# A change to a kernel

A Trainium2 kernel in raw Bass. Each change is traced through the code before it is run; then its result is given, and at the end why.

## The inputs

From the reference program:

~~~python
kernel_name = 'mk_adj_seq_d1_adj_512_18ca49'
_drawn_inputs = setup_inputs
def setup_inputs(seed: int = 0):
    np.random.seed(seed)
    _w = jnp.asarray
    def _rec_inputs():
        import jax
        import jax.numpy as jnp
        _gk = jax.random.key(seed)
        x = -0.0005207 + 1.001 * jax.random.normal(jax.random.fold_in(_gk, 1), (8192, 512), jnp.float32)
        _a = jax.random.bernoulli(jax.random.fold_in(_gk, 2), 0.00195312, (8192, 8192))
        adj = _a.astype(jnp.int32)
        return x, adj
    x, adj = _rec_inputs()
    def _L0_gnn_setup():
        import jax, jax.numpy as jnp
        import numpy as np
        N, DIM = (4096, 512)
        F_OUT = DIM // 8
        HID = int(DIM * 2.0)
        ALPHA = 0.2
        MASK_VAL = -9000000000000000.0
        def _layernorm(x, g, b, eps=1e-05):
            mu = x.mean(-1, keepdims=True)
            var = ((x - mu) ** 2).mean(-1, keepdims=True)
            return (x - mu) * jax.lax.rsqrt(var + eps) * g + b
        key = jax.random.key(seed)
        ks = jax.random.split(key, 8)
        x = jax.random.normal(ks[0], (N, DIM), jnp.float32)
        adj = jax.random.randint(ks[1], (N, N), 0, 2, jnp.int32)
        W = jax.random.normal(ks[2], (DIM, F_OUT), jnp.float32) * 0.1
        a = jax.random.normal(ks[3], (2 * F_OUT, 1), jnp.float32) * 0.1
        fc_w = jax.random.normal(ks[4], (DIM, F_OUT), jnp.float32) * 0.1
        fc_b = jnp.zeros((DIM,), jnp.float32)
        ln1_g = jnp.ones((DIM,), jnp.float32)
        ln1_b = jnp.zeros((DIM,), jnp.float32)
        ln2_g = jnp.ones((DIM,), jnp.float32)
        ln2_b = jnp.zeros((DIM,), jnp.float32)
        fc1_w = jax.random.normal(ks[5], (HID, DIM), jnp.float32) * 0.05
        fc1_b = jnp.zeros((HID,), jnp.float32)
        fc2_w = jax.random.normal(ks[6], (DIM, HID), jnp.float32) * 0.05
        fc2_b = jnp.zeros((DIM,), jnp.float32)
        return dict(x=x, adj=adj, W=W, a=a, fc_w=fc_w, fc_b=fc_b, ln1_g=ln1_g, ln1_b=ln1_b, ln2_g=ln2_g, ln2_b=ln2_b, fc1_w=fc1_w, fc1_b=fc1_b, fc2_w=fc2_w, fc2_b=fc2_b)
    _L0_gnn_all = _L0_gnn_setup()
    _L0_gnn_in = {k: v for k, v in _L0_gnn_all.items() if k in ('W', 'a', 'fc_w', 'fc_b', 'ln1_g', 'ln1_b', 'ln2_g', 'ln2_b', 'fc1_w', 'fc1_b', 'fc2_w', 'fc2_b', )}
    del _L0_gnn_all
    return {
        "x": x,
        "adj": adj,
        "L0_gnn_W": _L0_gnn_in["W"],
        "L0_gnn_a": _L0_gnn_in["a"],
        "L0_gnn_fc_w": _L0_gnn_in["fc_w"],
        "L0_gnn_fc_b": _L0_gnn_in["fc_b"],
        "L0_gnn_ln1_g": _L0_gnn_in["ln1_g"],
        "L0_gnn_ln1_b": _L0_gnn_in["ln1_b"],
        "L0_gnn_ln2_g": _L0_gnn_in["ln2_g"],
        "L0_gnn_ln2_b": _L0_gnn_in["ln2_b"],
        "L0_gnn_fc1_w": _L0_gnn_in["fc1_w"],
        "L0_gnn_fc1_b": _L0_gnn_in["fc1_b"],
        "L0_gnn_fc2_w": _L0_gnn_in["fc2_w"],
        "L0_gnn_fc2_b": _L0_gnn_in["fc2_b"],
    }
def setup_inputs(seed=0):
    import zlib
    import numpy as np
    out = dict(_drawn_inputs(seed))
    spreads = {'L0_gnn_fc_b': (0.0, 0.1),
     'L0_gnn_ln1_g': (1.0, 0.2),
     'L0_gnn_ln1_b': (0.0, 0.1),
     'L0_gnn_ln2_g': (1.0, 0.2),
     'L0_gnn_ln2_b': (0.0, 0.1),
     'L0_gnn_fc1_b': (0.0, 0.1),
     'L0_gnn_fc2_b': (0.0, 0.1)}
    factors = {}
    for name, (base, spread) in spreads.items():
        noise = np.random.default_rng([zlib.crc32(name.encode()), seed]).standard_normal(out[name].shape)
        drawn = base * np.exp(spread * noise) if base else spread * noise
        out[name] = jnp.asarray(drawn.astype(out[name].dtype))
    for name, factor in factors.items():
        out[name] = (out[name] * factor).astype(out[name].dtype)
    return out
~~~

## The kernel

This version passes the check below. Parts that the changes do not touch are left out, as marked.

~~~python
from contextlib import ExitStack
import concourse.bass as bass
from concourse import mybir
F32 = mybir.dt.float32
F32R = mybir.dt.float32r
BF16 = mybir.dt.bfloat16
I32 = mybir.dt.int32
I8 = mybir.dt.int8
U8 = mybir.dt.uint8
U32 = mybir.dt.uint32
FP8 = mybir.dt.float8e4
ALU = mybir.AluOpType
ACT = mybir.ActivationFunctionType
AX_X = mybir.AxisListType.X
RMAX = bass.bass_isa.ReduceOp.max
P = 128
Q = 32
SLOPE = 0.2
EPS = 1e-5
HEADROOM = 48.0
EDGE_BYTE = 0x40
EDGE_WORD = 0x40404040
class Steps:
    def __init__(self, eng, sem, before):
        self.eng, self.sem, self.n = eng, sem, before
    def did(self, ins):
        ins.then_inc(self.sem, 1)
        self.n = self.n + 1
    def wait(self):
        self.eng.wait_ge(self.sem, self.n)
def gat_layer(nc, x, adj, columns, fc_wT, fc_b, fc1_wT, fc2_wT, fc2_b, out):
    N, D = x.shape
    F = fc_wT.shape[0]
    HID = fc1_wT.shape[1]
    KC = D // P
    HC = HID // P
    C1 = F + 1
    PART = 3 * C1
    NB = N // 512
    SUB = 4
    NBL = 16
    STG = 4
    QC = N // 4
    NT = N // P
    RING = 2
    EARLY = 14
    STOCK = 20
    EARLY_AFTER = {6: 0, 14: 1}
    EARLY_BYTES = {7: 0, 15: 1}
    EARLY_TURN = {8: 0, 14: 1}
    EARLY_SIGNS = {11: 0, 12: 1, 13: 2, 14: 3}
    BYTES = 2
    WARM = 40
    CR = 4
    W1_ORDER = (0, 2, 4, 6, 1, 3, 5, 7)
    SPLIT_AT = ((), (), (0,), (2, 4), (6,), (1, 3), (8,), (5, 9), (7, 10), (11,), (12,), (13,), (14,), (15,))
    SPLIT_ORDER = [c for at in SPLIT_AT for c in at]
    def splits(j):
        return SPLIT_AT[j] if 0 <= j < len(SPLIT_AT) else ()
    def act_chunks(n, b):
        return range(1 if n and b in (3, 4, 5) else 2, 4)
    EV = 14
    assert D == 512 and F == 64 and HID == 1024 and N == 8192
    s_dram = nc.dram_tensor("f_src_rows", [1, N], F32).ap()
    with ExitStack() as ctx:
        def sb(name, shape, dt):
            return ctx.enter_context(nc.sbuf_tensor(name, shape, dt))
        def sem(name):
            return ctx.enter_context(nc.semaphore(name))
        with ExitStack() as prep:
            whs = prep.enter_context(nc.sbuf_tensor("whs", [P, NT, F], F32))
            adj_more = prep.enter_context(nc.sbuf_tensor("adj_more", [P, 4, 2048], I32))
            xT = prep.enter_context(nc.sbuf_tensor("xT", [P, 4, 512], F32))
            fcs = prep.enter_context(nc.sbuf_tensor("fcs", [P, D], F32))
        with ExitStack() as staged:
            staged.enter_context(nc.sbuf_tensor("below_staged", [P, 12288], F32))
            adj_last = staged.enter_context(nc.sbuf_tensor("adj_last", [P, 4, 2048], I32))
        with ExitStack() as raw:
            raw.enter_context(nc.sbuf_tensor("below_raw", [P, 8192], F32))
            w2_raw = raw.enter_context(nc.sbuf_tensor("w2_raw", [P, HC, D], F32))
            w1_raw = raw.enter_context(nc.sbuf_tensor("w1_raw", [P, KC, HID], F32))
# ... lines 82 to 122 left out
        acc = ctx.enter_context(nc.psum_tensor("acc", [P, SUB, 512], F32))
        rowp = ctx.enter_context(nc.psum_tensor("rowp", [P, 2, 512], F32))
        turn = ctx.enter_context(nc.psum_tensor("turn", [P, 2, 512], F32))
# ... lines 126 to 132 left out
        def w_of(j):
            return w1_raw[:, j // 2, 512 * (j % 2):512 * (j % 2) + 512] if j < 8 else w2_raw[:, j - 8, :]
# ... lines 135 to 146 left out
        def adj_landed(q):
            if q >= STOCK or EARLY <= q < EARLY + RING:
                return piece_landed[q % RING], 64 * (1 if q < STOCK else (q - STOCK) // RING + 2)
            return early_landed[q if q < EARLY else q - RING], 64
# ... lines 151 to 183 left out
        xT_ready = sem("xT_ready")
        wh_done = sem("wh_done")
        wh_ready = sem("wh_ready")
        table_step = sem("table_step")
        s_stored = sem("s_stored")
# ... lines 189 to 230 left out
        w_low = sem("w_low")
# ... lines 232 to 235 left out
        def _(sp):
            def load_xin(b, u, quarters=(0, 2, 1, 3)):
                for q in quarters:
                    sp.dma_start(xin[u][Q * q:Q * q + Q, :],
                                 x[bass.ds(QC * q + P * b, P), :].rearrange("(p k) d -> p (k d)", k=4))\
                      .then_inc(xin_landed[u], 16)
            def adj_quarters(n, i, qs):
                for q in qs:
                    col = QC * q + 512 * (i // SUB)
                    yield q, adj[bass.ds(n * 512 + (i % SUB) * P, P), col:col + 512].rearrange("(g r) c -> r g c", r=Q)
            def load_piece(n, i, quarters=(0, 1)):
                at = adj_at(16 * n + i)
                for q, rows in adj_quarters(n, i, quarters):
                    sp.dma_start(at[Q * q:Q * q + Q, :].rearrange("r (g c) -> r g c", g=4), rows)\
                      .then_inc(adj_landed(16 * n + i)[0], 16)
            def load_early(q):
                load_piece(q // 16, q % 16, (0, 2, 1, 3))
            def load_srows(n):
                sp.dma_start(srows[:, n % 2, :], s_dram[0:1, bass.ds(n * 512, 512)].to_broadcast([P, 512]))\
                  .then_inc(srow_landed, 16)
            def s_rows_of(q, b0, b1):
                return s_dram[0:1, QC * q + P * b0:QC * q + P * b1].rearrange("a (b p k) -> (a p) b k", p=Q, k=4), \
                    s_tab[Q * q:Q * q + Q, 4 * b0:4 * b1].rearrange("p (b k) -> p b k", k=4)
            def load_w(j):
                src = fc1_wT[P * (j // 2):P * (j // 2) + P, 512 * (j % 2):512 * (j % 2) + 512] if j < 8 \
                    else fc2_wT[P * (j - 8):P * (j - 8) + P, :]
                sp.dma_start(w_of(j), src).then_inc(w_landed[j], 16)
            def load_x(m, p):
                sp.dma_start(xnext[:, :, :],
                             x[bass.ds(m * 512 + p * 256, 256), :].rearrange("(t p) d -> p t d", p=P))\
                  .then_inc(x_landed, 16)
            sp.dma_start(cst[:], columns).then_inc(const_landed, 16)
            for u in range(4):
                load_xin(u, u, (0, 1))
            for i, v in enumerate((fc_b, fc2_b)):
                sp.dma_start(biases[:, i, :], v.to_broadcast([P, D])).then_inc(late_landed, 16)
            for h in range(2):
                sp.dma_start(fcs[F * h:F * h + F, :], fc_wT).then_inc(late_landed, 16)
            for b in range(4, NBL):
                sp.wait_ge(x_turned, 4 * b - 12)
                load_xin(b, b % 4)
                if b in EARLY_AFTER:
                    load_early(EARLY_AFTER[b])
                if b == 8:
                    sp.wait_ge(wh_ready, 4)
                    sp.dma_start(*s_rows_of(0, 0, 4)).then_inc(first_s_stored, 16)
                if b == 10:
                    sp.wait_ge(first_s_stored, 16)
                    load_srows(0)
            for i in range(2, 7):
                load_early(i)
            for i in range(7, 12):
                load_early(i)
            sp.wait_ge(wh_ready, NBL)
            for q in range(4):
                sp.dma_start(*s_rows_of(q, 0 if q else 4, 16)).then_inc(s_stored, 16)
            for i in range(12, EARLY + RING):
                load_early(i)
            sp.wait_ge(s_stored, 64)
            sp.dma_start(snat, s_dram.rearrange("a (t p) -> (a t) p", p=P)).then_inc(s_landed, 16)
            sp.wait_ge(bytes_ready, 8)
            for q in (16, 17):
                load_early(q)
            sp.wait_ge(mask_step, 2)
            load_srows(1)
            sp.wait_ge(bytes_ready, 12)
            for q in (18, 19):
                load_early(q)
            sp.wait_ge(bytes_ready, 14)
            for c in W1_ORDER:
                load_w(c)
            for q in (20, 21):
                sp.wait_ge(bytes_ready, q - 5)
                load_piece(1, q - 16)
            load_x(0, 0)
            def store(m, p):
                sp.dma_start(out[bass.ds(m * 512 + p * 256, 256), :].rearrange("(t p) d -> p t d", p=P),
                             xrows[:, 2 * p:2 * p + 2, :]).then_inc(stored[p], 16)
            def ahead(n, j, last=False):
                if not (last and j >= 8 or 16 * n + j + 8 < STOCK + RING):
                    due = 16 * n + (j + 9 - RING)
                    sp.wait_ge(bytes_ready, due)
                    load_piece(n + (j + 8) // 16, (j + 8) % 16)
                if j == 4 and n and not last:
                    made = 32 * n + 2
                    sp.wait_ge(mask_step, made)
                    load_srows(n + 1)
            for j in range(14, 16):
                ahead(0, j)
            def iteration(n, first=False, last=False):
                for j in range(16):
                    ahead(n, j, last)
                    if first and j < 8:
                        load_w(8 + j)
                    if j == 2 and not first:
                        due = 2 * n - 3
                        sp.wait_ge(out_added, due)
                        store(n - 2, 0)
                    if j == 6:
                        due = 4 * n - 2
                        sp.wait_ge(x1_done, due)
                        load_x(n - 1, 1)
                    if j == 10 and not first:
                        due = 2 * n - 2
                        sp.wait_ge(out_added, due)
                        store(n - 2, 1)
                    if j == 13:
                        due = 4 * n
                        sp.wait_ge(x1_done, due)
                        load_x(n, 0)
# ... lines 346 to 362 left out
        def _(pool):
# ... lines 364 to 369 left out
            def inverse_of(b, s, used):
                pool.wait_ge(stats_done, b + 1)
                if used:
                    pool.wait_ge(wh_ready, b - 1)
                pool.tensor_tensor(rstd[:, s, :], mv[:, s, :, 1], eps[:], ALU.add).then_inc(var_step, 1)
                pool.wait_ge(var_step, b + 1)
                pool.tensor_tensor(rstd[:, s, :], rstd[:, s, :], mhalf[:], ALU.pow).then_inc(rstd_ready, 1)
# ... lines 377 to 383 left out
            def layer_norm(m, p):
                for t in range(2):
                    h = 2 * p + t
                    pool.wait_ge(aggr_done, 4 * m + (h + 1))
                    pool.tensor_tensor(rstd2[:, t:t + 1], mv2[:, t, 1:2], eps[:, 0:1], ALU.add).then_inc(var2_step, 1)
                    pool.wait_ge(var2_step, 4 * m + (h + 1))
                    pool.tensor_tensor(rstd2[:, t:t + 1], rstd2[:, t:t + 1], mhalf[:, 0:1], ALU.pow)\
                        .then_inc(rstd2_ready, 1)
# ... lines 392 to 395 left out
        def _(act):
            def load_xin(b, u):
                for q in (2, 3):
                    act.dma_start(xin[u][Q * q:Q * q + Q, :],
                                  x[bass.ds(QC * q + P * b, P), :].rearrange("(p k) d -> p (k d)", k=4))\
                       .then_inc(xin_landed[u], 16)
            def adj_quarters(n, i, qs):
                for q in qs:
                    col = QC * q + 512 * (i // SUB)
                    yield q, adj[bass.ds(n * 512 + (i % SUB) * P, P), col:col + 512].rearrange("(g r) c -> r g c", r=Q)
            def load_piece(n, i):
                at = adj_at(16 * n + i)
                for q, rows in adj_quarters(n, i, (2, 3)):
                    act.dma_start(at[Q * q:Q * q + Q, :].rearrange("r (g c) -> r g c", g=4), rows)\
                       .then_inc(adj_landed(16 * n + i)[0], 16)
# ... lines 411 to 414 left out
            def move_xT(b, k):
                act.wait_ge(x_turned, 4 * b + (k + 1))
                act.activation(xT[:, k, :], turn[:, k % 2, :], ACT.Copy).then_inc(xT_ready, 1)
            def early_bytes(i, part, parts):
                if not part:
                    act.wait_ge(*adj_landed(i))
                    if i >= BYTES:
                        act.wait_ge(turned, i + 1 - BYTES)
                cols = slice(2048 // parts * part, 2048 // parts * (part + 1))
                done = act.activation(byte_ring[:, i % BYTES, cols].bitcast(I8), adj_at(i)[:, cols], ACT.Sign,
                                      scale=-1.0, bias=0.5)
                if part == parts - 1:
                    done.then_inc(bytes_ready, 1)
            def early_sign(b, k):
                if b == 0 and k == 2:
                    act.wait_ge(srow_landed, 16)
                if k == 2:
                    act.wait_ge(wh_ready, b + 1)
                done = act.activation(sbi[:, b, :, k], srows[:, 0, :], ACT.Sign, bias=d_tab[:, 4 * b + k:4 * b + k + 1])
                if k == 3:
                    done.then_inc(act_signs, 1)
            def piece(b):
                for k in range(4):
                    if b == 0 and k == 3:
                        act.wait_ge(prep_sums, 1)
                    move_xT(b, k)
                    if b in EARLY_BYTES:
                        early_bytes(EARLY_BYTES[b], k, 4)
                    if b in EARLY_SIGNS and k in (1, 3):
                        early_sign(EARLY_SIGNS[b], 2 + k // 2)
# ... lines 445 to 450 left out
            act.activation(u_tab[:, :, 1], d_tab, ACT.Exp, scale=SLOPE, bias=dmax[:, 3:4]).then_inc(exps_done, 1)
            def parts(st, ts=(0, 1)):
                for t in ts:
                    for v in range(2):
                        act.wait_ge(uv_rest, 6 * st + 2 * t + v + 1)
                        c = PART * v + C1 * t
                        act.activation(uv[:, 16 * st:16 * st + 16, c:c + C1], uf[v], ACT.Copy).then_inc(uv_part, 1)
            def load_next(n, i, last=False):
                if not (last and i + RING >= 16):
                    done = 16 * n + (i + 1)
                    act.wait_ge(bytes_ready, done)
                    load_piece(n + (i + RING) // 16, (i + RING) % 16)
            def to_bytes(n, i):
                act.wait_ge(*adj_landed(16 * n + i))
                act.wait_ge(turned, 16 * n + (i + 1 - BYTES))
                act.activation(byte_ring[:, i % BYTES, :].bitcast(I8), adj_at(16 * n + i), ACT.Sign, scale=-1.0, bias=0.5)\
                   .then_inc(bytes_ready, 1)
            def take_signs(n, b):
                if b == 0:
                    act.wait_ge(srow_landed, 16 * n + 16)
                if not (16 * n + b < CR):
                    act.wait_ge(masks_used, 16 * n + (b + 1 - CR))
                for k in act_chunks(n, b):
                    last = act.activation(sbi[:, b % CR, :, k], srows[:, n % 2, :], ACT.Sign,
                                          bias=d_tab[:, 4 * b + k:4 * b + k + 1])
                last.then_inc(act_signs, 1)
# ... lines 477 to 480 left out
            def split_high(j):
                act.wait_ge(w_landed[j], 16)
                if j < 8:
                    act.activation(w1h[:, j // 2, 512 * (j % 2):512 * (j % 2) + 512], w_of(j), ACT.Copy,
                                   scale=lnc[:, 2, j // 2:j // 2 + 1]).then_inc(w_high, 1)
                else:
                    act.activation(w2h[:, j - 8, :], w_of(j), ACT.Copy).then_inc(w_high, 1)
            def move_hT(m, of=turn[:, 1, :]):
                act.wait_ge(h_turned, m + 1)
                act.activation(hT[:], of, ACT.Copy).then_inc(hT_ready, 1)
            def move_h2(m, p, t, of=turn[:, 1, :]):
                act.wait_ge(h2_turned, 4 * m + (2 * p + t + 1))
                act.activation(h2h[:, p, :, P * t:P * t + P], of.rearrange("p (c i) -> p c i", c=KC), ACT.Copy)\
                   .then_inc(h2h_ready, 1)
            def gelu(m, p, h, of=turn[:, 0, :]):
                act.wait_ge(fc1_done, 16 * m + (8 * p + h + 1))
                act.activation(m_f[:, h % 2, :], of[:, 0:256], ACT.Gelu, bias=c1[:, h:h + 1])
                act.activation(m_h[:, h % 2, :], of[:, 0:256], ACT.Gelu, bias=c1[:, h:h + 1])\
                   .then_inc(gelu_done, 1)
            def gelu_of_slot(n, j, halves):
                if j < 8 and halves > 1:
                    gelu(n - 2, 1, j)
                if j >= 8 and halves > 0:
                    gelu(n - 1, 0, j - 8)
            def chain(m, j):
                if j == 4:
                    move_hT(m)
                if j in (7, 8):
                    move_h2(m, 0, j - 7)
                if j in (14, 15):
                    move_h2(m, 1, j - 14)
            def slot(n, j, halves=2, last=False):
                if j >= 1:
                    gelu_of_slot(n, j - 1, halves)
                if halves:
                    chain(n - 1, j)
                if not (last and j >= 13 or n == 0 and j < 1):
                    take_signs(n + (j + 3) // 16, (j + 3) % 16)
                if n == 0 and j in (9, 10):
                    act.wait_ge(bytes_ready, j + 6)
                    load_piece(1, j - 5)
                if not (last and j >= 11 or 16 * n + j + 5 < STOCK):
                    load_next(n + (j + 5) // 16, (j + 5) % 16, last)
                if not (last and j >= 10):
                    to_bytes(n + (j + 6) // 16, (j + 6) % 16)
                if j == 15:
                    gelu_of_slot(n, 15, halves)
            for j in range(16):
                slot(0, j, halves=0)
                if j in (3, 5, 7, 9):
                    parts(2 + j // 6, ((j // 2 + 1) % 2,))
                if j == 10:
                    act.wait_ge(table_step, 9)
                    act.activation(ab_tab[:], ab_tab[:], ACT.Exp).then_inc(exps_done, 1)
                    act.activation(rstd[:, 0, :], mhalf[:], ACT.Gelu)
            for j in range(16):
                slot(1, j, halves=1)
                for c in splits(j):
                    split_high(c)
                if j == 7:
                    act.wait_ge(c1_ready, 1)
            for n in range(2, NB - 1):
                for j in range(16):
                    slot(n, j)
            for j in range(16):
                slot(NB - 1, j, last=True)
            m = NB - 1
            for j in range(8):
                if j == 3:
                    move_hT(m, of=acc[:, 3, :])
                if j >= 6:
                    move_h2(m, 0, j - 6, of=acc[:, 2 + j % 2, :])
# ... lines 553 to 560 left out
        def _(pe):
            def turn_x(b, u, k):
                for c in range(KC):
                    at = 512 * k + P * c
                    mm = pe.transpose(turn[:, k % 2, P * c:P * c + P], xin[u][:, at:at + P], ident[:])
                mm.then_inc(x_turned, 1)
            def weight_sums():
                pe.wait_ge(prep_step, 6)
                for c in range(KC):
                    mm = pe.matmul(rowp[:, 0, 0:66], b1rep[:, c, :], wx[:, c, :], start=(c == 0), stop=(c == KC - 1))
                mm.then_inc(prep_sums, 1)
                pe.wait_ge(prep_step, 11)
                for c in range(KC):
                    mm = pe.matmul(rowp[:, 1, 0:66], ones[:], wx[:, c, :], start=(c == 0), stop=(c == KC - 1))
                mm.then_inc(prep_sums, 1)
            def project_x(b, u, k):
                pe.wait_ge(xT_ready, 4 * b + (k + 1))
                for c in range(KC):
                    mm = pe.matmul(rowp[:, u % 2, 66 * k:66 * k + 66], xT[:, k, P * c:P * c + P], wx[:, c, :],
                                   start=(k == 0 and c == 0), stop=(c == KC - 1), skip_group_check=True)
                if k == 3:
                    mm.then_inc(wh_done, 1)
            def piece(b, u, landed):
                pe.wait_ge(xin_landed[u], landed)
                for k in range(4):
# ... lines 586 to 592 left out
                    if k == 0:
                        pe.wait_ge(wh_ready, b - 1)
            pe.wait_ge(const_made, 2)
            for i in range(WARM):
# ... lines 597 to 613 left out
            project_x(NBL - 1, 3, 3)
            pe.wait_ge(wh_ready, NBL)
            for g in range(8):
                mm = pe.matmul(turn[:, 1, :], ones[:], whs[:, 8 * g:8 * g + 8, :].rearrange("p t f -> p (t f)"),
                               start=(g == 0), stop=(g == 7))
            mm.then_inc(wsum_done, 1)
            def attend(n, b):
                pe.wait_ge(mask_step, 32 * n + (2 * b + 2))
                if n == 0:
                    pe.wait_ge(uv_rest, 6 * (b // 4) + 6)
                for s in range(SUB):
                    if b == 0 and not (n == 0):
                        pe.wait_ge(evac_step, EV * n + (s + 1 - EV))
                    for k in range(4):
                        c = 4 * b + k
                        pe.matmul(acc[:, s, 0:PART], eb[:, (b // 4) % 2, b % 4, P * s:P * s + P, k], uv[:, c, 0:PART],
                                  start=(c == 0), stop=(c == NT - 1), skip_group_check=True)
                        mm = pe.matmul(acc[:, s, PART:2 * PART], sbm[:, b % CR, P * s:P * s + P, k],
                                       uv[:, c, PART:2 * PART], start=False, stop=(c == NT - 1), skip_group_check=True)
                mm.then_inc(masks_used, 1)
            def turn_h(m, to=turn[:, 1, :]):
                pe.wait_ge(evac_step, EV * m + EV)
                if not (m == 0):
                    pe.wait_ge(h2l_ready, 4 * m)
                for s in range(SUB):
                    mm = pe.transpose(to[:, P * s:P * s + P], hcat[:, s, :].bitcast(F32), ident[:])
                mm.then_inc(h_turned, 1)
            def fc(m, p, t, to=turn[:, 1, :]):
                if p == 0 and t == 0:
                    pe.wait_ge(hT_ready, m + 1)
                if p == 1 and t == 0:
                    pe.wait_ge(h2l_ready, 4 * m + 2)
                if t:
                    pe.wait_ge(x1_done, 4 * m + (2 * p + 1))
                rows = hT[:, P * (2 * p + t):P * (2 * p + t) + P]
                pe.matmul(to, rows, fch[:], start=True, stop=False)
                pe.matmul(to, rows, fcl[:], start=False, stop=True).then_inc(fc_done, 1)
            def turn_h2(m, p, t, to=turn[:, 1, :]):
                pe.wait_ge(xhat2_ready, 4 * m + (2 * p + t + 1))
                if t == 0:
                    pe.wait_ge(x1_done, 4 * m + (2 * p + 2))
                else:
                    pe.wait_ge(h2l_ready, 4 * m + (2 * p + 1))
                for c in range(KC):
                    mm = pe.transpose(to[:, P * c:P * c + P], xhat[:, t, P * c:P * c + P], ident[:])
                mm.then_inc(h2_turned, 1)
            def fc1(m, p, h, to=turn[:, 0, :], free=0):
                if h == 0:
                    pe.wait_ge(h2l_ready, 4 * m + (2 * p + 2))
                if not (m == 0 and p == 0 and h == 0):
                    pe.wait_ge(gelu_done, 16 * m + (8 * p + h - free))
                for c in range(KC):
                    w, wl = w1h[:, c, P * h:P * h + P], w1l[:, c, P * h:P * h + P]
                    pe.matmul(to[:, 0:256], w, h2h[:, p, c, :], start=(c == 0), stop=False)
                    pe.matmul(to[:, 0:256], w, h2l[:, p, c, :], start=False, stop=False)
                    mm = pe.matmul(to[:, 0:256], wl, h2h[:, p, c, :], start=False, stop=(c == KC - 1))
                mm.then_inc(fc1_done, 1)
            def fc2(m, p, h):
                pe.wait_ge(m_ready, 16 * m + (8 * p + h + 1))
                if h == 0 and not (m == 0 and p == 0):
                    pe.wait_ge(out_added, 2 * m + p)
                for t in range(2):
                    hi, lo = m_h[:, h % 2, P * t:P * t + P], m_l[:, h % 2, P * t:P * t + P]
                    pe.matmul(rowp[:, t, :], hi, w2h[:, h, :], start=(h == 0), stop=False)
                    pe.matmul(rowp[:, t, :], hi, w2l[:, h, :], start=False, stop=False)
                    mm = pe.matmul(rowp[:, t, :], lo, w2h[:, h, :], start=False, stop=(h == HC - 1))
                if h == HC - 1:
                    mm.then_inc(fc2_done, 1)
            def chain(m, j):
                if j == 3:
                    turn_h(m)
                if j in (4, 5):
                    fc(m, 0, j - 4)
                if j in (6, 7):
                    turn_h2(m, 0, j - 6)
                if j in (11, 12):
                    fc(m, 1, j - 11)
                if j in (13, 14):
                    turn_h2(m, 1, j - 13)
            def slot(n, j, halves=2):
                if j:
                    attend(n, j)
                if halves:
                    chain(n - 1, j)
                if j < 8 and halves > 1:
                    fc1(n - 2, 1, j)
                if j >= 8:
                    fc1(n - 1, 0, j - 8)
                if j == 0 and halves > 1:
                    fc2(n - 2, 0, 7)
                if 1 <= j < 9 and halves > 1:
                    fc2(n - 2, 1, j - 1)
                if j >= 9:
                    fc2(n - 1, 0, j - 9)
                if j == 0:
                    attend(n, j)
            def fc1_bias(j):
                pe.wait_ge(w_landed[j], 16)
                for i in range(4):
                    h = 4 * (j % 2) + i
                    mm = pe.matmul(rowp[:, 0, h:h + 1], w_of(j)[:, P * i:P * i + P], lnc[:, 3, j // 2:j // 2 + 1],
                                   start=(j == 0 and i == 0), stop=(j >= 6), skip_group_check=True)
                mm.then_inc(c1_done, 1)
            for b in range(16):
                if b == 8:
                    pe.wait_ge(s_landed, 16)
                    pe.transpose(turn[:, 0, 0:NT], snat, ident[0:NT, 0:NT]).then_inc(s_turned, 1)
                attend(0, b)
            for j in range(16):
                if j == 8:
                    pe.wait_ge(w_low, SPLIT_ORDER.index(6) + 1)
                if j == 9:
                    pe.wait_ge(c1_ready, 1)
                if j >= 9:
                    pe.wait_ge(w_low, SPLIT_ORDER.index(j - 1) + 1)
                if j < 4:
                    for c in W1_ORDER[2 * j:2 * j + 2]:
                        fc1_bias(c)
                slot(1, j, halves=1)
            pe.wait_ge(w_low, 16)
            for n in range(2, NB):
                for j in range(16):
                    slot(n, j)
            m = NB - 1
            for j in range(8):
                if j == 3:
                    turn_h(m, to=acc[:, 3, :])
# ... lines 741 to 767 left out
        def _(dve):
# ... lines 769 to 801 left out
            def keep_wh(b, u):
                dve.wait_ge(rstd_ready, b + 1)
                dve.wait_ge(wh_done, b + 1)
                got = rowp[:, u % 2, 0:264].rearrange("p (k f) -> p k f", k=4)
                dve.tensor_tensor(wh_scaled[:, u % 2], got, rstd[:, u % 2, :].unsqueeze(2).to_broadcast([P, 4, F + 2]), ALU.mult)\
                   .then_inc(wh_step, 1)
                dve.wait_ge(wh_step, b + 1)
                dve.tensor_tensor(whs[:, bass.ds(4 * b, 4), :], wh_scaled[:, u % 2, :, 0:F],
                                  crow[:, 0:F].unsqueeze(1).to_broadcast([P, 4, F]), ALU.add)
                dve.tensor_tensor(sd_tab[:, :, bass.ds(4 * b, 4)].rearrange("p v t -> p t v"), wh_scaled[:, u % 2, :, F:F + 2],
                                  crow[:, F:F + 2].unsqueeze(1).to_broadcast([P, 4, 2]), ALU.add).then_inc(wh_ready, 1)
            def split_fc():
                dve.wait_ge(late_landed, 16 * 4)
                dve.tensor_copy(fch[:], fcs[:]).then_inc(fc_high, 1)
                dve.wait_ge(fc_high, 1)
                dve.tensor_tensor(fcl[:], fcs[:], fch[:].bitcast(F32), ALU.subtract)
            stats(0, 0, 0)
            stats(1, 0, 1)
            tab = Steps(dve, table_step, 0)
            def uv_rows(st, t):
                if t == 0 and st:
                    dve.wait_ge(uv_rest, 6 * st)
                for v in range(2):
                    us = u_tab[:, 16 * st:16 * st + 16, v:v + 1]
# ... lines 826 to 829 left out
                    else:
                        c = PART * v + C1 * (t - 1)
                        dve.wait_ge(uv_part, 4 * st + 2 * t + v - 1)
                        rest = uf[v] if t == 1 else uv[:, 16 * st:16 * st + 16, c + C1:c + 2 * C1]
                        dve.tensor_tensor(rest, uf[v], uv[:, 16 * st:16 * st + 16, c:c + C1], ALU.subtract)\
                           .then_inc(uv_rest, 1)
            def row_tables():
                dve.wait_ge(s_turned, 1)
                tab.did(dve.tensor_scalar(t_tab, turn[:, 0, 0:NT], dmax[:, 1:2], None, ALU.add))
                tab.wait()
                tab.did(dve.scalar_tensor_tensor(lt_tab, t_tab, SLOPE, t_tab, ALU.mult, ALU.max))
                tab.wait()
                tab.did(dve.tensor_tensor(ab_tab[:, :, 0], t_tab, lt_tab, ALU.subtract))
                tab.did(dve.scalar_tensor_tensor(ab_tab[:, :, 1], t_tab, SLOPE, lt_tab, ALU.mult, ALU.subtract))
                tab.did(dve.tensor_reduce(wsum[:], turn[:, 1, :].rearrange("p (t f) -> p f t", f=F), AX_X, ALU.add))
            def turn_piece(n, i):
                st = i // SUB
                dve.wait_ge(bytes_ready, 16 * n + (i + 1))
                if i % SUB == 0 and not (16 * n + 4 * st < 8):
                    dve.wait_ge(masks_used, 16 * n + (4 * st - 4))
                g = 4 * (i % SUB)
                dst = edges[:, st % 2, :].rearrange("p (b g r) -> p g b r", b=4, r=Q)[:, g:g + 4, :, :]
                dve.transpose(dst, byte_ring[:, i % BYTES, :].bitcast(U32).rearrange("p (g b w) -> p g b w", g=4, b=4))\
                   .then_inc(turned, 1)
            def own_signs(n, b):
                if not (16 * n + b < CR):
                    dve.wait_ge(masks_used, 16 * n + (b + 1 - CR))
                if b == 0:
                    dve.wait_ge(srow_landed, 16 * n + 16)
                for k in range(act_chunks(n, b).start):
                    last = dve.tensor_scalar(sbu[:, b % CR, :, k], srows[:, n % 2, :], nd_tab[:, 4 * b + k:4 * b + k + 1],
                                             float(EDGE_BYTE), ALU.is_lt, ALU.mult)
                last.then_inc(dve_signs, 1)
            def masks(n, b):
                at = 32 * n + 2 * b
                st = b // 4
                e = edges[:, st % 2, 512 * (b % 4):512 * (b % 4) + 512]
                sg = signs[:, b % CR, :]
                if b % 4 == 0:
                    dve.wait_ge(turned, 16 * n + (4 * st + 4))
                dve.wait_ge(act_signs, 16 * n + (b + 1))
                dve.wait_ge(dve_signs, 16 * n + (b + 1))
                dve.scalar_tensor_tensor(sg, e, EDGE_WORD, sg, ALU.bitwise_and, ALU.bitwise_and).then_inc(mask_step, 1)
                dve.wait_ge(mask_step, at + 1)
                dve.scalar_tensor_tensor(e, e, EDGE_WORD, sg, ALU.bitwise_and, ALU.bitwise_xor).then_inc(mask_step, 1)
            def sum_parts(m):
                ev = Steps(dve, evac_step, EV * m)
                dve.wait_ge(masks_used, 16 * m + 16)
                for s in range(SUB):
                    ev.did(dve.tensor_reduce(red[:, s, :, :], accp[:, s, :, :, :], AX_X, ALU.add))
            def attention_rows(m, half):
                ev = Steps(dve, evac_step, EV * m + (SUB + 5 * half))
                none, total, inverse = den[:, 0, :], den[:, 1, :], den[:, 2, :]
                if half:
                    ev.wait()
                    ev.did(dve.tensor_tensor(hp, none.unsqueeze(2).to_broadcast([P, SUB, F]),
                                             wsum[:].unsqueeze(1).to_broadcast([P, SUB, F]), ALU.mult))
                    ev.wait()
                    ev.did(dve.tensor_tensor(num[:, :, 0:F], num[:, :, 0:F], hp, ALU.add))
                    ev.wait()
                    ev.did(dve.tensor_tensor(hp, num[:, :, 0:F], inverse.unsqueeze(2).to_broadcast([P, SUB, F]),
                                             ALU.mult))
                    ev.wait()
                    ev.did(dve.tensor_copy(hcat[:, :, 0:F], hp))
                    ev.wait()
                    ev.did(dve.tensor_tensor(hcat[:, :, F:2 * F], hp, hcat[:, :, 0:F].bitcast(F32), ALU.subtract))
                    return
                ev.wait()
                ab = ab_tab[:, bass.ds(4 * m, 4), :].unsqueeze(3).to_broadcast([P, SUB, 2, C1])
                ev.did(dve.tensor_tensor(red, red, ab, ALU.mult))
                ev.wait()
                ev.did(dve.tensor_tensor(num, red[:, :, 0, :], red[:, :, 1, :], ALU.add))
                ev.wait()
                ev.did(dve.tensor_scalar(none, num[:, :, F], 0.0, None, ALU.is_equal))
                ev.wait()
                ev.did(dve.scalar_tensor_tensor(total, none, float(N), num[:, :, F], ALU.mult, ALU.add))
                ev.wait()
                ev.did(dve.reciprocal(inverse, total))
            def split_low(j):
                dve.wait_ge(w_high, SPLIT_ORDER.index(j) + 1)
                raw = w_of(j)
                if j < 8:
                    dve.wait_ge(c1_done, W1_ORDER.index(j) + 1)
                    cols = slice(512 * (j % 2), 512 * (j % 2) + 512)
                    dve.scalar_tensor_tensor(w1l[:, j // 2, cols], raw, lnc[:, 2, j // 2:j // 2 + 1],
                                             w1h[:, j // 2, cols].bitcast(F32), ALU.mult, ALU.subtract)\
                       .then_inc(w_low, 1)
                else:
                    dve.tensor_tensor(w2l[:, j - 8, :], raw, w2h[:, j - 8, :].bitcast(F32), ALU.subtract)\
                       .then_inc(w_low, 1)
            def bias_x(m, p):
                dve.wait_ge(x_landed, 32 * m + (16 * p + 16))
                dve.tensor_tensor(xnext[:], xnext[:], biases[:, 0:1, :].to_broadcast([P, 2, D]), ALU.add)\
                   .then_inc(x_biased, 1)
            def bias_out(m, p):
                dve.wait_ge(xhat2_ready, 4 * m + (2 * p + 2))
                xr = xrows[:, 2 * p:2 * p + 2, :]
                dve.tensor_tensor(xr, xr, biases[:, 1:2, :].to_broadcast([P, 2, D]), ALU.add).then_inc(out_biased, 1)
            def add_out(m, p):
                dve.wait_ge(out_biased, 2 * m + (p + 1))
                dve.wait_ge(fc2_done, 2 * m + (p + 1))
                xr = xrows[:, 2 * p:2 * p + 2, :]
                dve.tensor_tensor(xr, rowp[:, :, :], xr, ALU.add).then_inc(out_added, 1)
            def add_attention(m, p, t, of=turn[:, 1, :]):
                at = 4 * m + (2 * p + t + 1)
                if t == 0:
                    dve.wait_ge(x_biased, 2 * m + (p + 1))
                    if not (m == 0):
                        dve.wait_ge(stored[p], 16 * m)
                dve.wait_ge(fc_done, at)
                xr = xrows[:, 2 * p + t, :]
                dve.tensor_tensor(xr, of, xnext[:, t, :], ALU.add).then_inc(x1_done, 1)
                dve.wait_ge(x1_done, at)
                dve.bn_stats(stat[:, t, :], xr).then_inc(bn_done, 1)
                dve.wait_ge(bn_done, at)
                dve.bn_aggr(mv2[:, t, :], stat[:, t, :]).then_inc(aggr_done, 1)
            def normalise2(m, p, t):
                dve.wait_ge(rstd2_ready, 4 * m + (2 * p + t + 1))
                dve.tensor_scalar(xhat[:, t, :], xrows[:, 2 * p + t, :], mv2[:, t, 0:1], rstd2[:, t:t + 1],
                                  ALU.subtract, ALU.mult).then_inc(xhat2_ready, 1)
            def low_h2(m, p, t, of=turn[:, 1, :]):
                dve.wait_ge(h2h_ready, 4 * m + (2 * p + t + 1))
                dve.tensor_tensor(h2l[:, p, :, P * t:P * t + P], of.rearrange("p (c i) -> p c i", c=KC),
                                  h2h[:, p, :, P * t:P * t + P].bitcast(F32), ALU.subtract).then_inc(h2l_ready, 1)
            def low_m(m, p, h):
                dve.wait_ge(gelu_done, 16 * m + (8 * p + h + 1))
                dve.tensor_tensor(m_l[:, h % 2, :], m_f[:, h % 2, :], m_h[:, h % 2, :].bitcast(F32), ALU.subtract)\
                   .then_inc(m_ready, 1)
            def slot(n, j, halves=2, last=False):
                m = n - 1
                def turns(*ahead):
                    for i in ahead:
                        if not (last and j + i >= 16):
                            turn_piece(n + (j + i) // 16, (j + i) % 16)
                def low_m_of(j):
                    if j < 8 and halves > 1:
                        low_m(n - 2, 1, j)
                    if j >= 8 and halves > 0:
                        low_m(n - 1, 0, j - 8)
                if j == 0 and halves > 1:
                    low_m(n - 2, 0, 7)
                if j == 1 and halves > 1:
                    add_out(n - 2, 0)
                if j == 9 and halves > 1:
                    add_out(n - 2, 1)
                if not (last and j >= 13 or n == 0 and j < 1):
                    own_signs(n + (j + 3) // 16, (j + 3) % 16)
                if halves:
                    if j in (7, 8):
                        low_h2(m, 0, j - 7)
                    if j in (14, 15):
                        low_h2(m, 1, j - 14)
                if j:
                    low_m_of(j - 1)
                if halves:
                    if j in (5, 6):
                        add_attention(m, 0, j - 5)
                    if j in (12, 13):
                        add_attention(m, 1, j - 12)
                if j % 4 == 0 and not (n == 0 and j == 0):
                    turns(4, 5)
                if j % 4 in (1, 2):
                    turns(5)
                if not (last and j >= 14 or n == 0 and j < 2):
                    masks(n + (j + 2) // 16, (j + 2) % 16)
                if halves:
                    if j < 2:
                        attention_rows(m, j)
                    if j in (5, 6):
                        normalise2(m, 0, j - 5)
                    if j in (12, 13):
                        normalise2(m, 1, j - 12)
                    if j == 3:
                        bias_x(m, 0)
                    if j == 10:
                        bias_x(m, 1)
                    if j == 11:
                        bias_out(m, 0)
                if j == 2 and halves > 1:
                    bias_out(m - 1, 1)
                if j == 15:
                    sum_parts(n)
            for b in range(NBL):
# ... lines 1013 to 1021 left out
                if b == 3:
                    dve.wait_ge(wh_ready, 4)
                    tab.did(dve.tensor_scalar(nd_tab[:, 0:16], d_tab[:, 0:16], -1.0, None, ALU.mult))
                    tab.wait()
            dve.wait_ge(wh_ready, NBL)
            tab.did(dve.tensor_reduce(dmax[:, 0:1], d_tab, AX_X, ALU.max))
            tab.did(dve.tensor_scalar(nd_tab[:, 16:NT], d_tab[:, 16:NT], -1.0, None, ALU.mult))
# ... lines 1029 to 1044 left out
            turn_piece(0, 4)
            turn_piece(0, 5)
            for j in range(16):
                slot(0, j, halves=0)
                if j in (2, 4, 6):
                    uv_rows(2, j // 2 - 1)
                if j in (6, 8, 10):
                    uv_rows(3, j // 2 - 3)
                if j == 1:
                    dve.wait_ge(wsum_done, 1)
                if j == 9:
                    row_tables()
            dve.wait_ge(exps_done, 2)
            for j in range(16):
                slot(1, j, halves=1)
                if j == 5:
                    dve.wait_ge(c1_done, 8)
                    dve.tensor_tensor(c1[:], rowp[:, 0, 0:HC], b1c, ALU.add).then_inc(c1_ready, 1)
                for c in splits(j - 1):
                    split_low(c)
            for n in range(2, NB - 1):
                for j in range(16):
                    slot(n, j)
            for j in range(16):
                slot(NB - 1, j, last=True)
            m = NB - 1
            low_m(m - 1, 0, 7)
# ... lines 1072 to 1104 left out
_INS = ["x", "adj", "columns", "fc_wT", "fc_b", "fc1_wT", "fc2_wT", "fc2_b"]
def kernel(x, adj, L0_gnn_W, L0_gnn_a, L0_gnn_fc_w, L0_gnn_fc_b, L0_gnn_ln1_g, L0_gnn_ln1_b, L0_gnn_ln2_g,
# ... lines 1107 to 1111 left out
    def columns(v):
        return np.asarray(v).reshape(-1, 128).T
# ... lines 1114 to 1125 left out
    for name in _INS:
        v = np.ascontiguousarray(given[name])
        arrays[f"in_{name}"] = v
        args.append(nc.dram_tensor(f"in_{name}", v.shape, mybir.dt.from_np(v.dtype), kind="ExternalInput").ap())
    args.append(nc.dram_tensor("out_rows", arrays["in_x"].shape, mybir.dt.float32, kind="ExternalOutput").ap())
# ... lines 1131 to 1134 left out
~~~

## The check

Each version is built for the chip and then run in the instruction-level simulator with its race detector on. The run must end, and the outputs must be finite and agree with the reference within bounds. A version can fail by a data race, a semaphore race, a deadlock, NaN or inf, wrong values, a read of memory that it has not written, or a refusal by the build. The simulator fills memory that was never written with NaN and refuses most reads of bytes that still belong to an earlier tile.

## Change 1, to the kernel above

~~~diff
--- before.py
+++ after.py
@@ -53,8 +53,11 @@
     WARM = 40
     CR = 4
     W1_ORDER = (0, 2, 4, 6, 1, 3, 5, 7)
-    SPLIT_AT = ((), (), (0,), (2, 4), (6,), (1, 3), (8,), (5, 9), (7, 10), (11,), (12,), (13,), (14,), (15,))
+    SPLIT_AT = ((), (), (), (), (0, 2), (4, 6), (1,), (8,), (3, 9), (5, 10), (7, 11), (12,), (13,), (14,), (15,))
     SPLIT_ORDER = [c for at in SPLIT_AT for c in at]
+    def splits_for(j):
+        needs = [c for c in range(8) if c % 2 == 0 or j >= 12] + ([j - 1] if j > 8 else [])
+        return max(SPLIT_ORDER.index(c) for c in needs) + 1
     def splits(j):
         return SPLIT_AT[j] if 0 <= j < len(SPLIT_AT) else ()
     def act_chunks(n, b):
@@ -271,9 +274,15 @@
                 sp.dma_start(biases[:, i, :], v.to_broadcast([P, D])).then_inc(late_landed, 16)
             for h in range(2):
                 sp.dma_start(fcs[F * h:F * h + F, :], fc_wT).then_inc(late_landed, 16)
+            def store_s(st):
+                sp.wait_ge(wh_ready, 4 * st + 4)
+                for q in range(0 if st else 1, 4):
+                    sp.dma_start(*s_rows_of(q, 4 * st, 4 * st + 4)).then_inc(s_stored, 16)
             for b in range(4, NBL):
                 sp.wait_ge(x_turned, 4 * b - 12)
                 load_xin(b, b % 4)
+                if b in (9, 12, 14):
+                    store_s((b - 9) // 2)
                 if b in EARLY_AFTER:
                     load_early(EARLY_AFTER[b])
                 if b == 8:
@@ -286,12 +295,10 @@
                 load_early(i)
             for i in range(7, 12):
                 load_early(i)
-            sp.wait_ge(wh_ready, NBL)
-            for q in range(4):
-                sp.dma_start(*s_rows_of(q, 0 if q else 4, 16)).then_inc(s_stored, 16)
             for i in range(12, EARLY + RING):
                 load_early(i)
-            sp.wait_ge(s_stored, 64)
+            store_s(3)
+            sp.wait_ge(s_stored, 16 * 15)
             sp.dma_start(snat, s_dram.rearrange("a (t p) -> (a t) p", p=P)).then_inc(s_landed, 16)
             sp.wait_ge(bytes_ready, 8)
             for q in (16, 17):
@@ -325,8 +332,8 @@
             def iteration(n, first=False, last=False):
                 for j in range(16):
                     ahead(n, j, last)
-                    if first and j < 8:
-                        load_w(8 + j)
+                    if first and 2 <= j < 10:
+                        load_w(8 + j - 2)
                     if j == 2 and not first:
                         due = 2 * n - 3
                         sp.wait_ge(out_added, due)
@@ -533,8 +540,27 @@
                     act.wait_ge(table_step, 9)
                     act.activation(ab_tab[:], ab_tab[:], ACT.Exp).then_inc(exps_done, 1)
                     act.activation(rstd[:, 0, :], mhalf[:], ACT.Gelu)
+            FETCH = ((5,), (), (6,), (7,), (8,), (9,), (10,), (11,), (12,), (13,), (14, 15), (16,))
+            CONVERT = ((6,), (), (7,), (8,), (), (9,), (10,), (11,), (12,), (13,), (14, 15), (16, 17))
+            TAKE = ((3,), (4,), (5,), (6, 7), (), (8,), (9,), (10,), (11,), (12,), (13,), (14,))
+            def second_block(j):
+                if j >= 9:
+                    gelu_of_slot(1, j - 1, 1)
+                if j == 1:
+                    move_hT(0)
+                for b in TAKE[j]:
+                    take_signs(1, b)
+                for i in FETCH[j]:
+                    load_next(1 + i // 16, i % 16)
+                if j in (4, 5):
+                    move_h2(0, 0, j - 4)
+                for i in CONVERT[j]:
+                    to_bytes(1 + i // 16, i % 16)
             for j in range(16):
-                slot(1, j, halves=1)
+                if j < 12:
+                    second_block(j)
+                else:
+                    slot(1, j, halves=1)
                 for c in splits(j):
                     split_high(c)
                 if j == 7:
@@ -693,7 +719,9 @@
             def slot(n, j, halves=2):
                 if j:
                     attend(n, j)
-                if halves:
+                if n == 1 and j < 8:
+                    chain(0, j + 2 if 1 <= j < 6 else 0)
+                elif halves:
                     chain(n - 1, j)
                 if j < 8 and halves > 1:
                     fc1(n - 2, 1, j)
@@ -720,12 +748,10 @@
                     pe.transpose(turn[:, 0, 0:NT], snat, ident[0:NT, 0:NT]).then_inc(s_turned, 1)
                 attend(0, b)
             for j in range(16):
-                if j == 8:
-                    pe.wait_ge(w_low, SPLIT_ORDER.index(6) + 1)
                 if j == 9:
                     pe.wait_ge(c1_ready, 1)
-                if j >= 9:
-                    pe.wait_ge(w_low, SPLIT_ORDER.index(j - 1) + 1)
+                if j >= 8:
+                    pe.wait_ge(w_low, splits_for(j))
                 if j < 4:
                     for c in W1_ORDER[2 * j:2 * j + 2]:
                         fc1_bias(c)
@@ -975,7 +1001,7 @@
                 if not (last and j >= 13 or n == 0 and j < 1):
                     own_signs(n + (j + 3) // 16, (j + 3) % 16)
                 if halves:
-                    if j in (7, 8):
+                    if j in (7, 8) and n > 1:
                         low_h2(m, 0, j - 7)
                     if j in (14, 15):
                         low_h2(m, 1, j - 14)
@@ -986,10 +1012,15 @@
                         add_attention(m, 0, j - 5)
                     if j in (12, 13):
                         add_attention(m, 1, j - 12)
-                if j % 4 == 0 and not (n == 0 and j == 0):
-                    turns(4, 5)
-                if j % 4 in (1, 2):
-                    turns(5)
+                if n == 1 and j in (8, 9, 10):
+                    turns(4)
+                    if j == 10:
+                        turns(5)
+                else:
+                    if j % 4 == 0 and not (n == 0 and j == 0):
+                        turns(4, 5)
+                    if j % 4 in (1, 2):
+                        turns(5)
                 if not (last and j >= 14 or n == 0 and j < 2):
                     masks(n + (j + 2) // 16, (j + 2) % 16)
                 if halves:
@@ -1055,8 +1086,53 @@
                 if j == 9:
                     row_tables()
             dve.wait_ge(exps_done, 2)
+            def second_block(j):
+                if j == 0:
+                    attention_rows(0, 0)
+                    attention_rows(0, 1)
+                    own_signs(1, 3)
+                    turn_piece(1, 4)
+                    masks(1, 2)
+                if j == 1:
+                    own_signs(1, 4)
+                    masks(1, 3)
+                    turn_piece(1, 5)
+                if j == 2:
+                    own_signs(1, 5)
+                    bias_x(0, 0)
+                    turn_piece(1, 6)
+                    add_attention(0, 0, 0)
+                if j == 3:
+                    own_signs(1, 6)
+                    turn_piece(1, 7)
+                    masks(1, 4)
+                    normalise2(0, 0, 0)
+                    masks(1, 5)
+                    add_attention(0, 0, 1)
+                if j == 4:
+                    own_signs(1, 7)
+                    masks(1, 6)
+                    normalise2(0, 0, 1)
+                    low_h2(0, 0, 0)
+                    masks(1, 7)
+                    turn_piece(1, 8)
+                if j == 5:
+                    own_signs(1, 8)
+                    low_h2(0, 0, 1)
+                    turn_piece(1, 9)
+                if j == 6:
+                    own_signs(1, 9)
+                    turn_piece(1, 10)
+                if j == 7:
+                    own_signs(1, 10)
+                    turn_piece(1, 11)
+                    masks(1, 8)
+                    masks(1, 9)
             for j in range(16):
-                slot(1, j, halves=1)
+                if j < 8:
+                    second_block(j)
+                else:
+                    slot(1, j, halves=1)
                 if j == 5:
                     dve.wait_ge(c1_done, 8)
                     dve.tensor_tensor(c1[:], rowp[:, 0, 0:HC], b1c, ALU.add).then_inc(c1_ready, 1)
~~~

### Trace

1. The hunks in order.
- `SPLIT_AT` becomes a 15-slot table and `splits_for(j)` is new: `w_high`, `w_low`.
- SP `store_s(st)` stores source rows in four groups at b = 9, 12, 14 and after the loop: `s_dram`, `s_tab`, `s_stored`, `wh_ready`.
- The old single store goes; the `snat` wait becomes `16 * 15`.
- `load_w(8 + j)` moves from slots 0..7 to slots 2..9: `w2_raw`, `w_landed`.
- ACT gains the tables `FETCH`, `CONVERT`, `TAKE` and `second_block(j)` for block 1, j < 12: `bytes_ready`, `act_signs`, `byte_ring`, `sbi`, the `adj` ring, `hT`, `h2h`.
- PE in block 1, j < 8, runs `chain(0, j + 2)` for j = 1..5: `turn` bank 1.
- PE weight waits become `splits_for(j)`.
- DVE `slot` skips `low_h2` at 7, 8 for n = 1 and spreads its `turns`.
- DVE gains its own `second_block(j)` for j < 8: `edges`, `sbu`, `evac_step`, `xhat`, `h2l`.

2. `SPLIT_ORDER` is now 0,2,4,6,1,8,3,9,5,10,7,11,12,13,14,15, so all 16 chunks appear once. `splits_for(8)` needs chunks 0,2,4,6: index 3, value 4. `splits_for(9)` adds 8: index 5, value 6. `splits_for(12)` needs 7 (index 10) and 11 (index 11): value 12. `fc1` with h < 4 reads columns below 512, the even chunks, and h >= 4 starts at j = 12. ACT and DVE both walk the same order, so the counts name the right chunks.

3. Do the `s_stored` counts add up? `store_s(0)` issues q = 1..3, three DMAs; st = 1, 2, 3 issue four each: 15, giving 240, matching `16 * 15`. `(b - 9) // 2` for 9, 12, 14 gives 0, 1, 2. The quarter (0, 0..4) is still stored under `first_s_stored`, which is waited for at b = 10. The removed `wh_ready >= NBL` wait is replaced by `sp.wait_ge(wh_ready, 4 * st + 4)`, 16 for st = 3. At b = 14 the wait is for `wh_ready` 12, needing x pieces 0..12, whose SP loads have been issued. Only the full total is waited for, so shared increments do no harm.

4. DVE block 1 coverage. Masks 2..9 are done by j = 7 and `slot(1, 8)` takes mask 10. Own signs 3..10 are followed by 11. Turns 4..11 are followed by 12 at j = 8, 13 at j = 9, 14 and 15 at j = 10, then 16 and 17 at j = 12. Each sequence is unbroken, so the positional counts hold.

5. Attention evacuation. `attention_rows(0, 0)` makes five steps after `SUB`, ending at 9, and half 1 starts from `SUB + 5`, also 9, with `ev.wait()`. Its five steps end at 14, which `turn_h(0)` awaits at PE slot 1. `attend(1, 0)` waits for `evac_step` s + 1, made by `sum_parts(0)`.

6. Block 1 PE chain: slot 1 `turn_h`, slots 2, 3 `fc`, slots 4, 5 `turn_h2`. In `turn` bank 1, `fc` t = 0 waits for `hT_ready`, t = 1 for `x1_done` 1, `turn_h2` t = 0 for `x1_done` 2, and t = 1 for `h2l_ready` 1. Every overwrite follows a read that is awaited.

7. ACT, run by hand. `slot(0, 15)` ended with `load_next(1, 4)` and `to_bytes(1, 5)`, so piece 21 is the last converted and `bytes_ready` is 22. (Some early conversions are left out, but `turn_piece` waits `bytes_ready >= 16 * n + (i + 1)`, and every printed increment of it is one per piece, on ACT.)
- j = 0: `load_next(1, 5)` waits for 22, met; `to_bytes(1, 6)` makes 23.
- j = 1: sign 4 and `move_hT(0)`, no fetch or conversion.
- j = 2: `load_next(1, 6)` waits for 23, met; `to_bytes(1, 7)` waits for `turned` 22, made by DVE's `turn_piece(1, 5)`; 24.
- j = 3: `take_signs(1, 7)` waits for `masks_used` 20, made by `attend(1, 3)`; `load_next(1, 7)` waits for 24, met; `to_bytes(1, 8)` waits for `turned` 23, made by `turn_piece(1, 6)`; 25.
- j = 4: `load_next(1, 8)` waits for 25, met; `move_h2(0, 0, 0)`; `CONVERT[4]` is empty, so the count stays 25.
- j = 5: `TAKE[5]` is 8, waiting for `masks_used` 21 from `attend(1, 4)`. `FETCH[5]` is 9.

8. Does `load_next(1, 9)` find its count? It runs `done = 16 * n + (i + 1)`, which is 26, then `act.wait_ge(bytes_ready, done)`. The count is 25. The 26th increment comes from `to_bytes(1, 9)`, in `for i in CONVERT[j]`, which stands after the `FETCH` loop of the same j = 5 on the same engine. ACT therefore waits for an increment that only a later ACT instruction makes.

9. Is the table alignment counted correctly? `FETCH` is (5), (), (6), (7), (8), (9), ... and `CONVERT` is (6), (), (7), (8), (), (9), ...: both hold 9 at index 5, and 10 at index 6. The old `slot` ran `load_next` for j + 5 before converting j + 6, so the piece whose conversion `load_next` waits for had been converted one slot earlier. The empty `CONVERT[4]` removes that lead of one.

10. Can another engine raise `bytes_ready`? The printed DVE and SP lines only wait on it, and the printed PE lines do not name it. An unseen extra increment would also release `turn_piece` before its bytes, against the one-count-per-piece waits throughout the printed code, such as ACT's `act.wait_ge(bytes_ready, j + 6)` at slot (0, 9), met exactly by piece 14. The wait at 26 is never met. The Trainium skill's page on debugging hangs lists an unsatisfiable set of semaphore waits as a cause of a hang.

11. The others then stop too. DVE j = 5 runs `low_h2(0, 0, 1)`, waiting for `h2h_ready` 2 from `move_h2(0, 0, 1)`, behind the stuck ACT wait. SP's `ahead(1, 4)` waits for `bytes_ready` 16 + 4 + 7 = 27. PE can go no further than the masks and conversions already given.

12. Does anything fail earlier? The delayed `load_w` only writes `w2_raw` later than before, and `split_high(8)` at slot 7 waits on `w_landed[8]`. `edges` half 0 is rewritten by `turn_piece(1, 8)` after `masks_used` 20, past the last reader `attend(1, 3)`. `take_signs(1, 6)` and `(1, 7)` wait for `masks_used` 19 and 20 before reusing `sbi` slots 2 and 3. No earlier unordered access appears; `adj_at` is left out, but the SP and ACT fetch waits still follow the conversions.

13. Weighing: the self-wait on ACT at block 1, j = 5 holds on every schedule, with `bytes_ready` at 25 against 26, and no earlier fault was found. The forecast is a deadlock.

Verdict before the run: it deadlocks (chance of passing: 3 in 100).

### Result

The version failed with a data race.

~~~text
RaceCondition: Single-core race (core 0)
WRITE(adj_last) without proper synchronization with prior op READ(xT) which is PE instruction #557, but this WRITE is only synchronized with PE instructions through #436. The current op is SDMA packets on HWDGE queue of SP (qSPDynamicHW) engines 0,1,2,3,4,5,6,7,8,9,10,11,12,13,14,15 (#122 on engine 0).
Prior Instruction I-5581 :  PE Matmult wait:S[xT_ready]>=64 out=[dt.float32@rowp_set+710:[[1024, 128], [1, 66]]] in=[dt.float32@m_f_set:[[512, 128], [1, 66]], dt.float32@xT_set+1536:[[2048, 128], [1, 128]]] start_tensor_calc=False stop_tensor_calc=False tile_size=(128, 128) tile_position=(0, 0) 
Current Instruction I-191 :  SP DMACopy out=[dt.int32@adj_last_set:[[8192, 32], [512, 4], [1, 512]]] in=[dt.int32@in_adj_set+1536:[[8192, 32], [262144, 4], [1, 512]]] queue=qSPDynamicHW mode=Copy oob_is_err=True cce_op=AluOpType.bypass single_packet=False ant_dge_precooked=True  update:S[early_landed12]+=16
~~~

## Trying a fix

The SP write into `adj_last`, counted on `early_landed12`, is `load_early(12)`. The PE read #557 of `xT` waits for `xT_ready` 64, so it belongs to `project_x(NBL - 1, 3, 3)`; the write is ordered only through PE #436. Both tensors start 12288 words into the same overlay. Change 1 removed `sp.wait_ge(wh_ready, NBL)` ahead of those loads; its equal, inside `store_s(3)`, now stands behind them. `wh_ready` 16 follows `wh_done` 16, hence that projection, so `store_s(3)` must precede the loop; that keeps the grouped stores. The race also hides step 8's self-wait: `load_next(1, 9)` needs 26 ahead of `to_bytes(1, 9)`, and `FETCH` and `CONVERT` meet again at 10 to 16. Converting before fetching supplies every such count with the tables kept.

~~~diff
--- before.py
+++ after.py
@@ -296,7 +296,7 @@
             for i in range(7, 12):
                 load_early(i)
+            store_s(3)
             for i in range(12, EARLY + RING):
                 load_early(i)
-            store_s(3)
             sp.wait_ge(s_stored, 16 * 15)
             sp.dma_start(snat, s_dram.rearrange("a (t p) -> (a t) p", p=P)).then_inc(s_landed, 16)
@@ -551,10 +551,10 @@
                 for b in TAKE[j]:
                     take_signs(1, b)
-                for i in FETCH[j]:
-                    load_next(1 + i // 16, i % 16)
                 if j in (4, 5):
                     move_h2(0, 0, j - 4)
                 for i in CONVERT[j]:
                     to_bytes(1 + i // 16, i % 16)
+                for i in FETCH[j]:
+                    load_next(1 + i // 16, i % 16)
             for j in range(16):
                 if j < 12:
~~~

`wh_ready` 16 again precedes the loads of pieces 12 to 15, and the 15 stores still total 240. Converting first needs landed pieces: each conversion in block 1 uses a piece fetched in an earlier slot, such as 9 fetched by `load_next(1, 7)` at j = 3, and 16 and 17 by j = 10. A walk of ACT, DVE, PE and SP through slot 12 finds no cycle. The remaining risk is an overlay among left-out allocations; a pass is likely. Chance of passing: 85 in 100.

The patched version passed the check.

The pass confirms that the two hunks together satisfy the check; neither was run alone, and the patched version was not run on a chip. The patch cures the race: the wait for `wh_ready` 16 again precedes the writes. It gives up the earlier loads of pieces 12 to 15. "`store_s(3)` must precede the loop" is too strong: `sp.wait_ge(wh_ready, NBL)` there would order them too.

## Why change 1 failed

A wait orders every DMA that the engine issues after it, not just the one it was written for. Before change 1, `sp.wait_ge(wh_ready, NBL)` guarded the `s_dram` stores and also the reuse of `xT` by `load_early(12)`. The SP waits that change 1 left before that load are `x_turned` up to 48, `wh_ready` up to 12 and `first_s_stored`; none covers pieces 12 to 15 of `x`.

By the code, a chip is exposed as well: adjacency words can replace `xT` before it is multiplied, or `move_xT` can overwrite the piece. Whether a given run is hit depends on timing (not run).

The trace in hindsight. Step 3 went wrong. It says the removed wait "is replaced by `sp.wait_ge(wh_ready, 4 * st + 4)`, 16 for st = 3", comparing the value but not the place, as if the wait served only the stores. Step 12's "No earlier unordered access appears" is therefore false.

The deadlock of steps 7 to 9 recounts correctly, but the run stopped earlier, at the race, so the hang was never reached. The patched version does not have it: at j = 5 the conversion of 9 makes `bytes_ready` 26 before `load_next(1, 9)` asks for it, and at j = 11 the count is 34 when `load_next(2, 0)` asks for 33. Step 11 names the wrong wait for SP: `ahead(1, 3)`, which asks for 26, would hold SP before it reached `ahead(1, 4)`. The forecast named the wrong failure because the fault met first was missed.

To carry over. When a change moves or deletes a wait, list every instruction that stood behind it, DMAs included, work out which bytes each one reads or writes, overlaid allocations included, and check that some wait still orders them. An equal wait placed after such an instruction does not order it.
